# A change to a kernel

A Trainium2 kernel in raw Bass. Each change is traced through the code before it is run; then its result is given, and at the end why.

## The inputs

From the reference program:

~~~python
kernel_name = 'mk_hybrid_d1_jaxref_r4_1c4de5'
~~~

The reference program's inputs, by name, type and shape:

~~~text
L0_attn_a_x: float32 [1, 2048, 512]
L0_attn_a_w_project: float32 [1536, 512]
L0_attn_a_w_out: float32 [512, 512]
L0_attn_b_time_decay: float32 [512]
L0_attn_b_time_first: float32 [512]
L0_attn_b_time_mix_k: float32 [1, 1, 512]
L0_attn_b_time_mix_v: float32 [1, 1, 512]
L0_attn_b_time_mix_r: float32 [1, 1, 512]
L0_attn_b_key_w: float32 [512, 512]
L0_attn_b_value_w: float32 [512, 512]
L0_attn_b_receptance_w: float32 [512, 512]
L0_attn_b_output_w: float32 [512, 512]
L0_ffn_gate_w: float32 [512, 32]
L0_ffn_w_gate: float32 [32, 512, 352]
L0_ffn_w_up: float32 [32, 512, 352]
L0_ffn_w_down: float32 [32, 352, 512]
L0_ffn_sw_gate: float32 [512, 704]
L0_ffn_sw_up: float32 [512, 704]
L0_ffn_sw_down: float32 [704, 512]
~~~

## The kernel

This version passes the check below. Parts that the changes do not touch are left out, as marked.

~~~python
from contextlib import ExitStack
import numpy as np
import concourse.bass as bass
from concourse import mybir
F32 = mybir.dt.float32
F32R = mybir.dt.float32r
BF16 = mybir.dt.bfloat16
I32 = mybir.dt.int32
U32 = mybir.dt.uint32
ALU = mybir.AluOpType
ACT = mybir.ActivationFunctionType
AX = mybir.AxisListType
P = 128
T = 2048
D = 512
KD = D // P
NT = T // P
BT = 4
NB = NT // BT
BW = BT * P
NH = 16
HD = D // NH
# ... lines 23 to 25 left out
class Chain:
    def __init__(self, eng, sem):
        self.eng, self.sem, self.n = eng, sem, 0
    def step(self, instruction):
        instruction.then_inc(self.sem, 1)
        self.n += 1
    def wait(self):
        self.eng.wait_ge(self.sem, self.n)
    def link(self, instruction):
        self.step(instruction)
        self.wait()
# ... lines 37 to 39 left out
    def sem(self, name):
        self.sems.append(self.nc.alloc_semaphore(name=name))
        return self.sems[-1]
# ... lines 43 to 50 left out
class Norm:
# ... lines 52 to 62 left out
    def vector_stats(self, chain, b, x):
        v = chain.eng
        for t in range(BT):
            chain.step(v.bn_stats(self.stats[:, b, t, :], x[:, t, :]))
        chain.wait()
        for t in range(BT):
            chain.step(v.bn_aggr(self.mean_var[:, b, t, :], self.stats[:, b, t, :]))
        chain.wait()
        v.tensor_scalar(self.var[:, b, :], self.mean_var[:, b, :, 1], EPS, None, ALU.add).then_inc(self.var_ready, 1)
# ... lines 72 to 74 left out
    def vector_rstd(self, chain, b):
        v = chain.eng
        v.wait_ge(self.std_ready, b + 1)
        chain.link(v.reciprocal(self.r0[:, b, :], self.std[:, b, :]))
        chain.link(v.tensor_tensor(self.half[:, b, :], self.r0[:, b, :], self.r0[:, b, :], ALU.mult))
        chain.link(v.tensor_tensor(self.half[:, b, :], self.half[:, b, :], self.var[:, b, :], ALU.mult))
        chain.link(v.tensor_scalar(self.half[:, b, :], self.half[:, b, :], -0.5, 1.5, ALU.mult, ALU.add))
        chain.link(v.tensor_tensor(self.rstd[:, b, :], self.r0[:, b, :], self.half[:, b, :], ALU.mult))
    def vector_normalize(self, v, b, t, out, x):
        return v.tensor_scalar(out, x, self.mean_var[:, b, t, 0:1], self.rstd[:, b, t:t + 1],
                               ALU.subtract, ALU.mult)
# ... lines 86 to 90 left out
def stage_qkv(k, x, wqkv, ident, values, qk_hi, qk_lo):
    nc = k.nc
    with ExitStack() as s:
        def sb(name, shape, dt=F32):
            return s.enter_context(nc.sbuf_tensor(name, shape, dt))
# ... lines 96 to 103 left out
        p_turn = s.enter_context(nc.psum_tensor("a_p_turn", [P, 2, BW], F32))
# ... lines 105 to 109 left out
        steps = k.sem("a_vector_steps")
# ... lines 111 to 115 left out
        lo_ready = k.sem("a_lo_ready")
# ... lines 117 to 121 left out
        with nc.Block() as block:
            @block.sync
            def _(sp):
# ... lines 125 to 128 left out
                for b in range(NB):
                    for c in range(NQK):
# ... lines 131 to 133 left out
                        sp.wait_ge(lo_ready, n + 1)
# ... lines 135 to 141 left out
            def _(act):
                for b in range(NB):
                    norm.scalar_root(act, b)
                for b in range(NB):
                    for i in range(PER):
                        n = b * PER + i
                        act.wait_ge(product, n + 1)
                        if i < NQK:
# ... lines 150 to 152 left out
                            act.activation(hi[:, q % NS, :], p_mm[:, n % 4, :], ACT.Copy).then_inc(hi_ready, 1)
                        else:
                            t = b * BT + i - NQK
                            act.activation(values[:, t, :], p_mm[:, n % 4, :], ACT.Copy).then_inc(v_ready, 1)
            @block.vector
            def _(v):
                chain = Chain(v, steps)
# ... lines 160 to 169 left out
                for b in range(NB):
                    for c in range(NQK):
# ... lines 172 to 175 left out
                        v.tensor_tensor(lo[:, q % NS, :], p_mm[:, (b * PER + c) % 4, :], hi[:, q % NS, :].bitcast(F32), ALU.subtract).then_inc(lo_ready, 1)
            @block.tensor
            def _(pe):
# ... lines 179 to 189 left out
                for b in range(NB):
                    pe.wait_ge(xT_ready, (b + 1) * KD)
                    for i in range(PER):
                        n = b * PER + i
                        if n >= 4:
                            f = n - 4
                            fb, fi = f // PER, f % PER
                            if fi < NQK:
                                pe.wait_ge(lo_ready, fb * NQK + fi + 1)
# ... lines 199 to 208 left out
                        m.then_inc(product, 1)
def stage_attention(k, ident, values, qk_hi, qk_lo, shift_rows, heads_out):
    nc = k.nc
# ... lines 212 to 237 stand in the diff
        zeros_b = sb("b_zeros", [P, P], BF16)
        part_max = sb("b_part_max", [P, NT, 2])
        neg_max = sb("b_neg_max", [P, NT])
        shift = sb("b_shift", [P, 2, NT])
        shift_t = sb("b_shift_t", [2 * NT, P])
        out_t = sb("b_out_t", [KV, 2, BW])
        recip = sb("b_recip", [P, BT, 1])
        p_rows = s.enter_context(nc.psum_tensor("b_p_rows", [P, NROWB, UW], F32))
        p_cols = s.enter_context(nc.psum_tensor("b_p_cols", [P, NCOL, BW], F32))
        p_out = s.enter_context(nc.psum_tensor("b_p_out", [P, BW], F32))
        p_turn = s.enter_context(nc.psum_tensor("b_p_turn", [P, BW], F32))
        turned_out = p_turn[:, 0:BT * KV].rearrange("p (t c) -> p t c", t=BT)
        turned_shift = p_turn[0:2 * NT, BT * KV:BT * KV + P]
# ... lines 251 to 257 stand in the diff
        shift_ready = k.sem("b_shift_ready")
        shift_turned = k.sem("b_shift_turned")
        shift_copied = k.sem("b_shift_copied")
        shift_stored = k.sem("b_shift_stored")
        shift_loaded = k.sem("b_shift_loaded")
        cols_ready = k.sem("b_cols_ready")
        probs_ready = k.sem("b_probs_ready")
        probs_free = k.sem("b_probs_free")
        out_free = k.sem("b_out_free")
        out_turned = k.sem("b_out_turned")
# ... lines 268 to 273 stand in the diff
                chain = Chain(pool, blank)
                for i in range(2):
                    chain.link(pool.memset(k_stack[i][NPART:P, :].bitcast(F32), 1.0))
# ... lines 277 to 283 stand in the diff
                pool.affine_select(out=mask[:], in_=zeros_b[:], compare_op=ALU.is_ge, fill=MASKED,
# ... lines 285 to 290 stand in the diff
                def load_stacks(head, i):
                    for part, (q, kk) in enumerate(((qk_hi, qk_hi), (qk_hi, qk_lo), (qk_lo, qk_hi))):
                        dst = slice(part * HD, (part + 1) * HD)
                        sp.dma_start(q_stack[i][dst, :].bitcast(F32), q[bass.ds(head * HD, HD), :]).then_inc(loaded[i], 16)
                        sp.dma_start(k_stack[i][dst, :].bitcast(F32), kk[bass.ds(head * HD + D, HD), :]).then_inc(loaded[i], 16)
# ... lines 296 to 304 left out
                with sp.Fori(0, NH // 2) as r:
                    for i in range(2):
                        n = r * 2 + i
                        move_shift(n + 1, 1 - i)
                        sp.wait_ge(probs_free, (n + 1) * NSTEP + NPROB)
                        load_stacks((n + 2) % NH, i)
                for i in range(2):
                    sp.wait_ge(loaded[i], (NH // 2 + 1) * LOADED)
            @block.scalar
# ... lines 314 to 344 stand in the diff
                def reduce_unit(n, u):
                    t, half = units[u]
                    w = min((t + 1) * P - half * UW, UW)
                    v.wait_ge(rows_ready, n * NU + u + 1)
                    v.tensor_reduce(part_max[:, t, half:half + 1], p_rows[:, u % NROWB, 0:w], AX.X, ALU.max).then_inc(rows_free, 1)
                def head_shift(n):
                    v.wait_ge(rows_free, (n + 1) * NU + NROWB)
                    v.tensor_reduce(neg_max[:], part_max[:], AX.X, ALU.max, negate=True).then_inc(chain_max, 1)
                    v.wait_ge(chain_max, n * 2 + 1)
                    v.tensor_copy(shift[:, 0, :].bitcast(F32R), neg_max[:]).then_inc(chain_max, 1)
                    v.wait_ge(chain_max, n * 2 + 2)
# ... lines 356 to 364 stand in the diff
                for u in range(NU):
                    reduce_unit(0, u)
                head_shift(0)
                with v.Fori(0, NH // 2) as r:
                    for i in range(2):
                        n = r * 2 + i
# ... lines 371 to 379 stand in the diff
                pe.wait_ge(const, N_CONST)
                pe.sem_inc(probs_free, NPROB)
                def rows_unit(n, i, u):
                    t, half = units[u]
                    w = min((t + 1) * P - half * UW, UW)
                    pe.wait_ge(rows_free, n * NU + u + 1)
                    for c in range(0, w, BW):
                        cw = min(BW, w - c)
                        diagonal = half * UW + c + cw == (t + 1) * P
                        mm = pe.matmul(p_rows[:, u % NROWB, c:c + cw], q_stack[i][0:NPART, t * P:(t + 1) * P],
                                       k_stack[i][0:NPART, half * UW + c:half * UW + c + cw], start=True, stop=not diagonal)
                        if diagonal:
                            mm = pe.matmul(p_rows[:, u % NROWB, c + cw - P:c + cw], ident_b[:], mask[:], start=False, stop=True)
# ... lines 393 to 403 stand in the diff
                        mm = pe.matmul(p_cols[:, m % NCOL, 0:P], ident_b[:], mask_t[:], start=False, stop=True)
                    mm.then_inc(cols_ready, 1)
                def products(n, i, m):
                    j, kt = steps[m]
# ... lines 408 to 416 stand in the diff
                    for t in range(BT):
                        mm = pe.transpose(turned_out[:, t, :], out_t[:, j % 2, t * P:(t + 1) * P], ident[0:KV, 0:KV])
                    mm.then_inc(out_turned, 1)
                pe.wait_ge(loaded[0], LOADED)
                for u in range(NU):
                    rows_unit(0, 0, u)
                turn_shift(0)
                with pe.Fori(0, NH // 2) as r:
                    for i in range(2):
                        n = r * 2 + i
                        pe.wait_ge(shift_loaded, (n + 1) * 16)
                        pe.wait_ge(v_head_ready, n + 1)
                        for m in range(NSTEP):
                            scores(n, i, m)
                            if m == FIRST:
# ... lines 432 to 443 stand in the diff
    nc = k.nc
    with ExitStack() as s:
        def sb(name, shape, dt=F32):
            return s.enter_context(nc.sbuf_tensor(name, shape, dt))
        w = sb("c_w", [P, KD, D])
        heads_t = sb("c_heads_t", [P, 2, KD, P])
        p_turn = s.enter_context(nc.psum_tensor("c_p_turn", [P, 2, KD, P], F32))
# ... lines 451 to 454 left out
        with nc.Block() as block:
# ... lines 456 to 460 left out
            def _(act):
                for t in range(NT):
# ... lines 463 to 465 left out
                    act.activation(heads_t[:, t % 2, :, :], p_turn[:, t % 2, :, :], ACT.Copy).then_inc(turned_copied, 1)
            @block.vector
            def _(v):
                v.wait_ge(x_loaded, 16)
                for t in range(NT):
                    v.wait_ge(product, t + 1)
                    v.tensor_tensor(resid[:, t, :], p_mm[:, t % 2, :], resid[:, t, :], ALU.add).then_inc(added, 1)
# ... lines 473 to 512 left out
class Dispatch:
    def __init__(self, k, scope, name):
        def sb(what, shape, dt):
            return scope.enter_context(k.nc.sbuf_tensor(f"{name}_{what}", shape, dt))
# ... lines 517 to 522 left out
def stage_router(k, name, ident, resid, gate_w, shared_up, shared_down, xn_rows, acc_rows, disp):
    nc = k.nc
    with ExitStack() as s:
        def sb(what, shape, dt=F32):
            return s.enter_context(nc.sbuf_tensor(f"{name}_{what}", shape, dt))
# ... lines 528 to 590 left out
        def sem(what):
            return k.sem(f"{name}_{what}")
        w_loaded, gate_loaded = sem("w_loaded"), sem("gate_loaded")
        consts, pool_steps, steps = sem("consts"), sem("pool_steps"), sem("vector_steps")
# ... lines 595 to 607 left out
        with nc.Block() as block:
# ... lines 609 to 629 left out
            def _(pool):
# ... lines 631 to 645 left out
                for b in range(NB):
                    for f in range(NF):
# ... lines 648 to 653 left out
                        pool.tensor_tensor(hidden[0:z, b % 2, f, :], act_gate[0:z, n % NG, :], up[0:z, n % NG, :], ALU.mult).then_inc(hidden_ready, 1)
                    for i in range(BT):
# ... lines 656 to 659 left out
                        pool.tensor_tensor(acc[:, t % 2, :], down[:, t % 2, :], resid[:, t, :], ALU.add).then_inc(acc_ready, 1)
            @block.scalar
            def _(act):
# ... lines 663 to 665 left out
                act.activation(score[:], top[:, :, 0:TOPK], ACT.Exp, scale=-1.0).then_inc(exp_ready, 1)
                for b in range(NB):
                    for f in range(NF):
# ... lines 669 to 675 left out
                        act.activation(up[0:z, n % NG, :], p_mm[0:z, 2 * (n % 2) + 1, :], ACT.Copy).then_inc(up_copied, 1)
                    for i in range(BT):
# ... lines 678 to 681 left out
                        act.activation(down[:, t % 2, :], p_down[:], ACT.Copy).then_inc(down_copied, 1)
            @block.vector
            def _(v):
                chain = Chain(v, steps)
# ... lines 686 to 701 left out
                for g in range(GROUPS):
                    rival = group_max[:, :, g:g + 1]
                    if g > 0:
                        chain.step(v.tensor_tensor(beaten[:, :, 0:g], rival.to_broadcast([P, NT, g]), group_max[:, :, 0:g], ALU.is_gt))
                    if g < GROUPS - 1:
                        chain.step(v.tensor_tensor(beaten[:, :, g + 1:GROUPS], rival.to_broadcast([P, NT, GROUPS - 1 - g]),
                                                   group_max[:, :, g + 1:GROUPS], ALU.is_ge))
                    chain.link(v.memset(beaten[:, :, g:g + 1], 0.0))
                    chain.link(v.tensor_tensor(rank[:], rank[:], beaten[:], ALU.add))
                chain.link(v.tensor_scalar(penalty[:], rank[:], GROUPS_KEPT - 0.5, LOWEST, ALU.is_gt, ALU.mult))
                chain.link(v.tensor_tensor(masked[:].rearrange("p t (g e) -> p t g e", g=GROUPS),
                                           logits[:].rearrange("p t (g e) -> p t g e", g=GROUPS),
                                           penalty[:].unsqueeze(3).to_broadcast([P, NT, GROUPS, EPG]), ALU.add))
# ... lines 715 to 717 left out
                for t in range(NT):
                    chain.step(v.max_index(top_id[:, t, :], top[:, t, :], masked[:, t, :]))
                chain.wait()
                chain.link(v.tensor_copy(top_idf[:], top_id[:]))
                for kk in range(TOPK):
                    chain.step(v.tensor_tensor(chosen[:, kk, :, :], iota_e[:].unsqueeze(1).to_broadcast([P, NT, E]),
                                               top_idf[:, :, kk:kk + 1].to_broadcast([P, NT, E]), ALU.is_equal))
                chain.wait()
                chain.link(v.tensor_tensor(taken[:], chosen[:, 0], chosen[:, 1], ALU.add))
                for kk in range(2, TOPK):
                    chain.link(v.tensor_tensor(taken[:], taken[:], chosen[:, kk], ALU.add))
                v.tensor_copy(taken_b[:], taken[:].rearrange("p t e -> p (t e)")).then_inc(taken_ready, 1)
                v.wait_ge(exp_ready, 1)
                chain.link(v.tensor_scalar(score[:], score[:], 1.0, None, ALU.add))
                chain.link(v.reciprocal(score[:], score[:]))
                chain.link(v.tensor_reduce(score_sum[:], score[:], AX.X, ALU.add))
                chain.link(v.reciprocal(score_sum[:], score_sum[:]))
                chain.link(v.tensor_tensor(weight[:], score[:], score_sum[:].unsqueeze(2).to_broadcast([P, NT, TOPK]), ALU.mult))
# ... lines 736 to 756 left out
                for n, (kk, t) in enumerate(hots):
# ... lines 758 to 761 left out
                    v.tensor_scalar(tile_hot[:, r, 0, :], iota_p[:], tile_of[:, kk, t:t + 1], token1[:, t:t + 1], ALU.is_equal, ALU.mult).then_inc(hot_ready, 1)
                    v.tensor_scalar(tile_hot[:, r, 1, :], iota_p[:], tile_of[:, kk, t:t + 1], weight[:, t, kk:kk + 1], ALU.is_equal, ALU.mult).then_inc(hot_ready, 1)
# ... lines 764 to 770 left out
                chain.step(v.tensor_scalar(disp.row_ids[:, 0:TILES], unfilled[:], -1.0, None, ALU.add))
                chain.link(v.tensor_scalar(ended[:], end[:], own_p[:], None, ALU.is_le))
                chain.link(v.tensor_reduce(of_tile[:, 0:1], ended[:], AX.X, ALU.add))
                chain.link(v.tensor_scalar(of_tile[:, 0:1], of_tile[:, 0:1], float(E - 1), None, ALU.min))
                chain.link(v.tensor_scalar(third_i[:], of_tile[:, 0:1], 171.0, None, ALU.mult))
                chain.link(v.tensor_scalar(third_i[:], third_i[:], 9, None, ALU.arith_shift_right))
                chain.link(v.tensor_copy(third_f[:], third_i[:]))
                chain.link(v.scalar_tensor_tensor(of_tile[:, 1:2], third_f[:], -float(SLOTS), of_tile[:, 0:1], ALU.mult, ALU.add))
                v.tensor_scalar(of_tile[:, 1:2], of_tile[:, 1:2], float(WORDS), None, ALU.mult).then_inc(column_ready, 1)
                v.wait_ge(row_ready, 1)
                chain.step(v.tensor_copy(disp.tile_expert[:, 0:TILES], p_table[0:1, 0:TILES]))
                chain.step(v.tensor_copy(disp.tile_slot[:, 0:TILES], p_table[0:1, TILES:2 * TILES]))
                chain.step(v.memset(disp.tile_expert[:, TILES:], 0))
                chain.step(v.memset(disp.tile_slot[:, TILES:], 0))
                chain.step(v.memset(disp.release[:], 1))
                chain.wait()
                assert PER_TURN == 4
                chain.link(v.tensor_scalar(disp.n_turns[:], end[0:1, E - 1:E], PER_TURN - 2.0, None, ALU.add))
                chain.link(v.tensor_scalar(disp.n_turns[:], disp.n_turns[:], 2, None, ALU.arith_shift_right))
                chain.link(v.tensor_scalar(disp.release[:, SLOTS:E], end[0:1, 0:E - SLOTS], 1.0, None, ALU.add))
# ... lines 791 to 850 left out
def stage_experts(k, name, ident, up_w, down_w, xn_rows, acc_rows, disp):
    nc = k.nc
    with ExitStack() as s:
        def sb(what, shape, dt=F32):
            return s.enter_context(nc.sbuf_tensor(f"{name}_{what}", shape, dt))
# ... lines 856 to 864 left out
        p_turn = s.enter_context(nc.psum_tensor(f"{name}_p_turn", [P, KD, P], F32))
# ... lines 866 to 869 left out
        def sem(what):
            return k.sem(f"{name}_{what}")
        consts, loaded, gathered, turned, rows_ready = sem("consts"), sem("loaded"), [sem(f"gathered{i}") for i in range(2)], sem("turned"), sem("rows_ready")
        products_ready, gate_ready, hidden_ready, hidden_turned, hidden_copied = sem("products_ready"), sem("gate_ready"), sem("hidden_ready"), sem("hidden_turned"), sem("hidden_copied")
        tiles_done, y_ready, y_free, added = sem("tiles_done"), sem("y_ready"), sem("y_free"), sem("added")
# ... lines 875 to 877 left out
        def number(eng, ap, most):
            return eng.value_load(ap, min_val=0, max_val=most)
        def turns(eng):
            return number(eng, disp.n_turns[0:1, 0:1], MAX_TURNS)
        with nc.Block() as block:
            @block.sync
            def _(sp):
                with sp.Fori(0, E) as e:
                    sp.wait_ge(tiles_done, number(sp, disp.release[0:1, bass.ds(e, 1)], TILES))
                    sp.sem_inc(slot_free, 1)
                    at = (e % SLOTS) * WORDS
                    sp.dma_start(ring[:, bass.ds(at, UP)], up_w[bass.ds(e, 1), :, :].rearrange("e p w -> (e p) w")).then_inc(loaded, 16)
                    sp.dma_start(ring[:, bass.ds(at + UP, (MC - 1) * D)].rearrange("p (c d) -> p c d", d=D),
                                 down_w[bass.ds(e, 1), 0:(MC - 1) * P, :].rearrange("e (c p) d -> p (e c) d", p=P)).then_inc(loaded, 16)
                    sp.dma_start(ring[0:MTAIL, bass.ds(at + UP + (MC - 1) * D, D)],
                                 down_w[bass.ds(e, 1), (MC - 1) * P:M, :].rearrange("e p d -> (e p) d")).then_inc(loaded, 16)
# ... lines 894 to 896 left out
            def _(pool):
                def gather(t, i):
                    pool.tensor_copy(ids_in[:, i:i + 1], disp.row_ids[:, bass.ds(t, 1)]).then_inc(ids_in_ready, 1)
                    pool.wait_ge(ids_in_ready, t + 1)
                    pool.sem_inc(gather_order, 1)
                    pool.indirect_dma_start(out=rows_in[:, i, :], out_offset=None, in_=xn_rows,
                                            in_offset=bass.IndirectOffsetOnAxis(ap=ids_in[:, i:i + 1].bitcast(U32), axis=0)).then_inc(gathered[i], 16)
                def add(t, i):
                    if not isinstance(t, int):
                        pool.wait_ge(added, t * 16)
                        pool.sem_inc(y_free, 1)
                    pool.tensor_copy(ids_out[:, i:i + 1], disp.row_ids[:, bass.ds(t, 1)]).then_inc(ids_out_ready, 1)
                    pool.wait_ge(ids_out_ready, t + 1)
                    pool.wait_ge(y_ready, t + 1)
                    pool.sem_inc(add_order, 1)
                    pool.indirect_dma_start(out=acc_rows, out_offset=bass.IndirectOffsetOnAxis(ap=ids_out[:, i:i + 1].bitcast(U32), axis=0),
                                            in_=y[:, i, :], in_offset=None, compute_op=ALU.add).then_inc(added, 16)
# ... lines 914 to 922 left out
                add(0, 0)
                with pool.Fori(0, MAX_TURNS) as r:
                    with pool.If(r < n_turns):
                        for q in range(PER_TURN):
# ... lines 927 to 929 left out
                            add(t, 1 - i)
# ... lines 931 to 937 left out
            def _(act):
                def copy_rows(t, i):
                    act.wait_ge(turned, t + 1)
                    act.activation(rows_t[:, i, :, :], p_turn[:], ACT.Copy).then_inc(rows_ready, 1)
# ... lines 942 to 944 left out
                def scale_y(t, i):
                    act.wait_ge(tiles_done, t + 2)
                    act.wait_ge(y_free, t + 1)
                    act.activation(y[:, i, :], p_y[:, i, :], ACT.Copy, scale=disp.row_weights[:, bass.ds(t, 1)]).then_inc(y_ready, 1)
# ... lines 949 to 952 left out
                with act.Fori(0, MAX_TURNS) as r:
# ... lines 954 to 962 left out
            def _(v):
                def multiply(t, i):
                    v.wait_ge(gate_ready, t + 1)
                    v.wait_ge(products_ready, 2 * t + 2)
                    v.tensor_tensor(hidden[:, i, 0:M], gate[:, i, :], p_up[:, i, 0:M], ALU.mult).then_inc(hidden_ready, 1)
# ... lines 968 to 974 left out
                with v.Fori(0, MAX_TURNS) as r:
# ... lines 976 to 981 left out
            def _(pe):
# ... lines 983 to 987 left out
                def up(t, i):
                    expert = number(pe, disp.tile_expert[0:1, bass.ds(t, 1)], E - 1)
                    at = number(pe, disp.tile_slot[0:1, bass.ds(t, 1)], (SLOTS - 1) * WORDS)
                    pe.wait_ge(loaded, (expert + 1) * LOADED)
                    pe.wait_ge(rows_ready, t + 1)
                    for g, p_g in enumerate((p_gate, p_up)):
                        for c in range(KD):
                            m = pe.matmul(p_g[:, i, 0:M], rows_t[:, i, c, :], ring[:, bass.ds(at + (c * 2 + g) * M, M)],
# ... lines 996 to 1002 left out
                def down(t, i):
                    at = number(pe, disp.tile_slot[0:1, bass.ds(t, 1)], (SLOTS - 1) * WORDS) + UP
                    pe.wait_ge(hidden_copied, t + 1)
                    for c in range(MC):
                        z = P if c < MC - 1 else MTAIL
                        m = pe.matmul(p_y[:, i, :], hidden_t[0:z, i, c, :], ring[0:z, bass.ds(at + c * D, D)],
# ... lines 1009 to 1016 left out
                with pe.Fori(0, MAX_TURNS) as r:
# ... lines 1018 to 1028 left out
def stage_rwkv(k, ident, x_rows, mixes, decay, first, w_kvr, w_out, out_rows):
    nc = k.nc
    K_, V_, R_ = range(3)
    with ExitStack() as s:
        def sb(what, shape, dt=F32):
            return s.enter_context(nc.sbuf_tensor(f"r_{what}", shape, dt))
# ... lines 1035 to 1045 left out
        pp = sb("pp", [P, KD, BW + 1])
        aa = sb("aa", [P, KD, BW + 1])
        bb = sb("bb", [P, KD, BW + 1])
# ... lines 1049 to 1051 left out
        peak = sb("peak", [P, KD, BW])
        e1 = sb("e1", [P, KD, BW])
        e2 = sb("e2", [P, KD, BW])
# ... lines 1055 to 1057 left out
        p_turn = s.enter_context(nc.psum_tensor("r_p_turn", [P, 2, BW], F32))
        p_mm = s.enter_context(nc.psum_tensor("r_p_mm", [P, 4, BW], F32))
        p_out = s.enter_context(nc.psum_tensor("r_p_out", [P, 2, D], F32))
        def sem(what):
            return k.sem(f"r_{what}")
        x_loaded, vec_loaded, w_loaded, wo_loaded = sem("x_loaded"), sem("vec_loaded"), sem("w_loaded"), sem("wo_loaded")
# ... lines 1064 to 1070 stand in the diff
        out_stored = [sem(f"out_stored{i}") for i in range(2)]
        x_tiles, out_tiles = rows(x_rows), rows(out_rows)
        NPROD = 3 * KD
        with nc.Block() as block:
# ... lines 1075 to 1096 left out
            def _(pool):
                chain = Chain(pool, pool_steps)
                for b in range(NB):
                    kb, vb = kvr[:, K_, b % 2], kvr[:, V_, b % 2]
# ... lines 1101 to 1108 stand in the diff
                    pool.wait_ge(scans_done, (b + 1) * 2 * KD)
# ... lines 1110 to 1118 stand in the diff
                def scale_mixes(b, j):
                    n = b * 3 + j
                    act.wait_ge(xT_ready, (b + 1) * (KD + 1))
                    if n >= NMIX:
                        act.wait_ge(product, (n - NMIX + 1) * KD)
                    for c in range(KD):
                        act.activation(mixed[:, n % NMIX, c, :], xT[:, b % 2, c, 1:BW + 1], ACT.Copy,
                                       scale=mix[:, j, c:c + 1]).then_inc(scaled, 1)
                def copy_products(b, j):
                    for c in range(KD):
                        n = b * NPROD + j * KD + c
                        act.wait_ge(product, n + 1)
                        if b >= 2 and c == 0:
                            act.wait_ge(y_ready, b - 1)
                        act.activation(kvr[:, j, b % 2, c, :], p_mm[:, n % 4, :], ACT.Exp if j == R_ else ACT.Copy,
                                       scale=-1.0 if j == R_ else 1.0).then_inc(copied, 1)
                def weights(b):
                    act.wait_ge(keep_exponent, (b + 1) * KD)
                    act.activation(keep[:], keep[:], ACT.Exp).then_inc(weights_ready, 1)
# ... lines 1138 to 1145 stand in the diff
                act.wait_ge(vec_loaded, 48)
                act.activation(w[:], w[:], ACT.Exp).then_inc(w_exp, 1)
                scale_mixes(0, K_)
                scale_mixes(0, V_)
# ... lines 1150 to 1168 left out
            def _(v):
                chain = Chain(v, steps)
# ... lines 1171 to 1184 left out
                def finish_mix(b, j):
                    n = b * 3 + j
                    for c in range(KD):
                        v.wait_ge(scaled, n * KD + c + 1)
                        v.scalar_tensor_tensor(mixed[:, n % NMIX, c, :], xT[:, b % 2, c, 0:BW], mix1[:, j, c:c + 1],
                                               mixed[:, n % NMIX, c, :], ALU.mult, ALU.add).then_inc(mixed_ready, 1)
                def recurrence_1(b):
                    kb = kvr[:, K_, b % 2]
                    if b == 0:
                        chain.step(v.memset(pp[:, :, 0:1], NEG))
# ... lines 1195 to 1201 stand in the diff
                    v.wait_ge(copied, b * NPROD + KD)
                    for c in range(KD):
                        v.tensor_tensor_scan(pp[:, c, 1:BW + 1], w[:, c:c + 1].to_broadcast([P, BW]), kb[:, c, :], pp[:, c, 0:1],
                                             ALU.add, ALU.max).then_inc(pp_ready, 1)
                    v.wait_ge(pp_ready, (b + 1) * KD)
                    if b >= 1:
                        v.wait_ge(y_ready, b)
                    for c in range(KD):
# ... lines 1210 to 1215 stand in the diff
                        v.tensor_tensor_scan(bb[:, c, 1:BW + 1], keep[:, c, :], take[:, c, :], bb[:, c, 0:1], ALU.mult, ALU.add).then_inc(scans_done, 1)
                    v.wait_ge(ev_ready, b + 1)
# ... lines 1218 to 1228 stand in the diff
                def add_out(b):
                    for t in range(b * BT, (b + 1) * BT):
                        v.wait_ge(out_ready, t + 1)
                        v.wait_ge(x_add_loaded[t % 2], 16 * (t // 2 + 1))
                        v.tensor_tensor(x_add[:, t % 2, :], p_out[:, t % 2, :], x_add[:, t % 2, :], ALU.add).then_inc(out_added, 1)
                front(0)
                v.wait_ge(w_exp, 1)
                chain.step(v.tensor_scalar(w[:], w[:], -1.0, None, ALU.mult))
                chain.step(v.tensor_scalar(mix1[:], mix[:], -1.0, 1.0, ALU.mult, ALU.add))
                chain.wait()
                finish_mix(0, K_)
                finish_mix(0, V_)
                for b in range(NB + 1):
                    if b < NB:
# ... lines 1243 to 1248 stand in the diff
                        finish_mix(b + 1, K_)
                    if b >= 1:
                        recurrence_2(b - 1)
                    if b + 1 < NB:
# ... lines 1253 to 1259 stand in the diff
                    pe.wait_ge(normed, (b + 1) * BT)
                    for c in range(KD):
                        n = b * KD + c
# ... lines 1263 to 1277 left out
                def output(b):
                    pe.wait_ge(y_ready, b + 1)
                    for i in range(BT):
                        t = b * BT + i
                        if t >= 2:
                            pe.wait_ge(out_added, t - 1)
                        for c in range(KD):
                            m = pe.matmul(p_out[:, t % 2, :], y[:, c, i * P:(i + 1) * P], wo[:, c, :], start=(c == 0), stop=(c == KD - 1))
                        m.then_inc(out_ready, 1)
                turn(0)
                pe.wait_ge(w_loaded, 16)
                pe.wait_ge(wo_loaded, 16)
                for b in range(NB):
# ... lines 1291 to 1300 stand in the diff
def lay_ffn(inputs):
    a = {n: np.asarray(inputs["L0_ffn_" + n]) for n in ("gate_w", "w_gate", "w_up", "w_down", "sw_gate", "sw_up", "sw_down")}
    pair = np.stack([a["w_gate"], a["w_up"]], 2)
# ... lines 1304 to 1326 left out
def build(nc, x, w_project, w_attn_out, gate_w, shared_up, shared_down, expert_up, expert_down,
          mixes, decay, first, w_kvr, w_rwkv_out, out):
    x2, out2 = x.rearrange("b t d -> (b t) d"), out.rearrange("b t d -> (b t) d")
    with ExitStack() as ctx:
# ... lines 1331 to 1333 left out
        ident = ctx.enter_context(nc.sbuf_tensor("ident", [P, P], F32))[:]
# ... lines 1335 to 1346 left out
        def attention(resid):
            with ExitStack() as s:
                values = s.enter_context(nc.sbuf_tensor("values", [P, NT, D], F32))
                stage_qkv(k, x2, w_project, ident, values, qk_hi, qk_lo)
                k.end_stage()
                heads = s.enter_context(nc.sbuf_tensor("heads", [P, NT, D], F32))
                stage_attention(k, ident, values, qk_hi, qk_lo, shift_rows, heads)
# ... lines 1354 to 1397 left out
~~~

## The check

Each version is built for the chip and then run in the instruction-level simulator with its race detector on. The run must end, and the outputs must be finite and agree with the reference within bounds. A version can fail by a data race, a semaphore race, a deadlock, NaN or inf, wrong values, a read of memory that it has not written, or a refusal by the build. The simulator fills memory that was never written with NaN and refuses most reads of bytes that still belong to an earlier tile.

## Change 1, to the kernel above

~~~diff
--- before.py
+++ after.py
@@ -212,26 +212,30 @@
     SCALE = HD ** -0.5
     NPART = 3 * HD
     NROW = NPART + 2
-    HV = HD + 1
+    HV = 2 * HD + 1
     KV = 3 * HD
     UW = 2 * BW
     units = [(t, u) for t in range(NT) for u in range(-(-(t + 1) * P // UW))]
     steps = [(j, kt) for j in range(NB) for kt in range((j + 1) * BT)]
     last_step = [m for m, (j, kt) in enumerate(steps) if kt == (j + 1) * BT - 1]
     NU, NSTEP = len(units), len(steps)
-    NPROB, NCOL, NROWB = 4, 2, 2
+    NPROB, NCOL, NROWB = 8, 2, 2
+    LAG = 3
     assert NSTEP % NPROB == 0 and NSTEP % NCOL == 0 and NU % NROWB == 0
-    FIRST, SPARE = 6, 6
+    FIRST, SPARE = 6, 8
     unit_at = [FIRST + n * (NSTEP - FIRST - SPARE) // NU for n in range(NU)]
     units_of = lambda m: [n for n in range(NU) if unit_at[n] == m]
-    turn_at = {last_step[j] + 3: j for j in range(NB - 1)}
+    turn_at = {last_step[j] + LAG + 3: j for j in range(NB - 1)}
     with ExitStack() as s:
         def sb(name, shape, dt=F32):
             return s.enter_context(nc.sbuf_tensor(name, shape, dt))
         q_stack = [sb(f"b_q_stack{i}", [P, T], F32R) for i in range(2)]
         k_stack = [sb(f"b_k_stack{i}", [P, T], F32R) for i in range(2)]
-        v_head = [sb(f"b_v_head{i}", [P, NT, HV]) for i in range(2)]
+        v_head = [sb(f"b_v_head{i}", [P, NT, HV], F32R) for i in range(2)]
         probs = sb("b_probs", [P, NPROB, BW])
+        probs_hi = sb("b_probs_hi", [P, NPROB, BW], F32R)
+        probs_lo = sb("b_probs_lo", [P, NPROB, BW], F32R)
+        head_sum = sb("b_head_sum", [P, BT, HD])
         mask = sb("b_mask", [P, P], BF16)
         mask_t = sb("b_mask_t", [P, P], BF16)
         ident_b = sb("b_ident", [P, P], BF16)
@@ -251,7 +255,9 @@
         blank = k.sem("b_blank")
         const = k.sem("b_const_ready")
         loaded = [k.sem(f"b_stack_loaded{i}") for i in range(2)]
-        v_head_ready = k.sem("b_v_head_ready")
+        v_hi_ready, v_head_ready = k.sem("b_v_hi_ready"), k.sem("b_v_head_ready")
+        lo_ready = [k.sem("b_lo_ready_even"), k.sem("b_lo_ready_odd")]
+        summed = k.sem("b_summed")
         rows_ready = k.sem("b_rows_ready")
         rows_free = k.sem("b_rows_free")
         chain_max = k.sem("b_max_steps")
@@ -268,6 +274,14 @@
         turned_free = k.sem("b_turned_free")
         recip_ready = k.sem("b_recip_ready")
         LOADED = 6 * 16
+        def width(m):
+            j, kt = steps[m]
+            return BW - max(kt - j * BT, 0) * P
+        def take_low_probs(eng, n, m):
+            q, w = m % NPROB, width(m)
+            eng.wait_ge(probs_ready, n * NSTEP + m + 1)
+            eng.tensor_tensor(probs_lo[:, q, 0:w], probs[:, q, 0:w], probs_hi[:, q, 0:w].bitcast(F32),
+                              ALU.subtract).then_inc(lo_ready[m % 2], 1)
         with nc.Block() as block:
             @block.gpsimd
             def _(pool):
@@ -277,7 +291,7 @@
                 chain.link(pool.memset(out_t[:], 0.0))
                 chain.link(pool.memset(zeros_b[:], 0.0))
                 for i in range(2):
-                    pool.memset(v_head[i][:, :, HD:HV], 1.0).then_inc(const, 1)
+                    pool.memset(v_head[i][:, :, 2 * HD:HV].bitcast(F32), 1.0).then_inc(const, 1)
                 pool.memset(part_max[:], LOWEST).then_inc(const, 1)
                 pool.affine_select(out=ident_b[:], in_=zeros_b[:], compare_op=ALU.not_equal, fill=1.0,
                                    base=0, pattern=[[-1, P]], channel_multiplier=1).then_inc(const, 1)
@@ -285,6 +299,19 @@
                                    base=0, pattern=[[-1, P]], channel_multiplier=1).then_inc(const, 1)
                 pool.affine_select(out=mask_t[:], in_=zeros_b[:], compare_op=ALU.is_ge, fill=MASKED,
                                    base=0, pattern=[[1, P]], channel_multiplier=-1).then_inc(const, 1)
+                def take_low_values(n, i):
+                    pool.wait_ge(v_hi_ready, n + 1)
+                    pool.tensor_tensor(v_head[i][:, :, HD:2 * HD], values[:, :, bass.ds((n % NH) * HD, HD)],
+                                       v_head[i][:, :, 0:HD].bitcast(F32), ALU.subtract).then_inc(v_head_ready, 1)
+                take_low_values(0, 0)
+                with pool.Fori(0, NH // 2) as r:
+                    for i in range(2):
+                        n = r * 2 + i
+                        for m in range(NSTEP):
+                            if m % 2 == 1:
+                                take_low_probs(pool, n, m)
+                            if m == NPROB:
+                                take_low_values(n + 1, 1 - i)
             N_CONST = 6
             @block.sync
             def _(sp):
@@ -314,31 +341,32 @@
             def _(act):
                 act.wait_ge(const, N_CONST)
                 def take_values(n, i):
-                    act.activation(v_head[i][:, :, 0:HD], values[:, :, bass.ds((n % NH) * HD, HD)], ACT.Copy).then_inc(v_head_ready, 1)
+                    act.activation(v_head[i][:, :, 0:HD], values[:, :, bass.ds((n % NH) * HD, HD)], ACT.Copy).then_inc(v_hi_ready, 1)
                 def copy_shift(n):
                     act.wait_ge(shift_turned, n + 1)
                     act.activation(shift_t[:], turned_shift, ACT.Copy).then_inc(shift_copied, 1)
+                def copy_out(n, j):
+                    act.wait_ge(probs_free, n * NSTEP + last_step[j] + 1 + NPROB)
+                    act.activation(out_t[0:HV, j % 2, :], p_out[0:HV, :], ACT.Copy).then_inc(out_free, 1)
                 act.sem_inc(out_free, 1)
                 take_values(0, 0)
                 copy_shift(0)
                 with act.Fori(0, NH // 2) as r:
                     for i in range(2):
                         n = r * 2 + i
-                        for m, (j, kt) in enumerate(steps):
-                            w = BW - max(kt - j * BT, 0) * P
+                        for m in range(NSTEP):
+                            if m - LAG - 1 in last_step:
+                                copy_out(n, last_step.index(m - LAG - 1))
+                            q, w = m % NPROB, width(m)
                             act.wait_ge(cols_ready, n * NSTEP + m + 1)
                             act.wait_ge(probs_free, n * NSTEP + m + 1)
-                            act.activation(probs[:, m % NPROB, 0:w], p_cols[:, m % NCOL, 0:w], ACT.Exp,
-                                           scale=SCALE).then_inc(probs_ready, 1)
+                            act.activation(probs[:, q, 0:w], p_cols[:, m % NCOL, 0:w], ACT.Exp, scale=SCALE)
+                            act.activation(probs_hi[:, q, 0:w], p_cols[:, m % NCOL, 0:w], ACT.Exp, scale=SCALE).then_inc(probs_ready, 1)
                             if m == NPROB - 1:
                                 take_values(n + 1, 1 - i)
-                            if m - 1 in last_step:
-                                jj = last_step.index(m - 1)
-                                act.wait_ge(probs_free, n * NSTEP + m + NPROB)
-                                act.activation(out_t[0:HV, jj % 2, :], p_out[0:HV, :], ACT.Copy).then_inc(out_free, 1)
-                        act.wait_ge(probs_free, (n + 1) * NSTEP + NPROB)
-                        act.activation(out_t[0:HV, (NB - 1) % 2, :], p_out[0:HV, :], ACT.Copy).then_inc(out_free, 1)
-                        copy_shift(n + 1)
+                            if m == NSTEP - 2:
+                                copy_shift(n + 1)
+                        copy_out(n, NB - 1)
             @block.vector
             def _(v):
                 v.wait_ge(const, N_CONST)
@@ -356,9 +384,13 @@
                     v.tensor_tensor(shift[:, 1, :], neg_max[:], shift[:, 0, :], ALU.subtract).then_inc(shift_ready, 1)
                 def head_out(n, j):
                     v.wait_ge(out_turned, n * NB + j + 1)
-                    v.reciprocal(recip[:], turned_out[:, :, HD:HV]).then_inc(recip_ready, 1)
+                    v.reciprocal(recip[:], turned_out[:, :, 2 * HD:HV]).then_inc(recip_ready, 1)
+                    v.tensor_copy(head_sum[:], turned_out[:, :, HD:2 * HD]).then_inc(summed, 1)
+                    v.wait_ge(summed, (n * NB + j) * 2 + 1)
+                    v.tensor_tensor(head_sum[:], head_sum[:], turned_out[:, :, 0:HD], ALU.add).then_inc(summed, 1)
+                    v.wait_ge(summed, (n * NB + j) * 2 + 2)
                     v.wait_ge(recip_ready, n * NB + j + 1)
-                    v.tensor_tensor(heads_out[:, j * BT:(j + 1) * BT, bass.ds(n * HD, HD)], turned_out[:, :, 0:HD],
+                    v.tensor_tensor(heads_out[:, j * BT:(j + 1) * BT, bass.ds(n * HD, HD)], head_sum[:],
                                     recip[:].to_broadcast([P, BT, HD]), ALU.mult).then_inc(turned_free, 1)
                 v.sem_inc(rows_free, NROWB)
                 v.sem_inc(turned_free, 1)
@@ -371,9 +403,12 @@
                         for m in range(NSTEP):
                             for u in units_of(m):
                                 reduce_unit(n + 1, u)
+                            if m % 2 == 0:
+                                take_low_probs(v, n, m)
+                            if m == unit_at[NU - 1] + 1:
+                                head_shift(n + 1)
                             if m in turn_at:
                                 head_out(n, turn_at[m])
-                        head_shift(n + 1)
                         head_out(n, NB - 1)
             @block.tensor
             def _(pe):
@@ -393,11 +428,13 @@
                     mm.then_inc(rows_ready, 1)
                 def turn_shift(n):
                     pe.wait_ge(shift_ready, n + 1)
-                    pe.wait_ge(turned_free, n * NB if not isinstance(n, int) else 1)
+                    pe.wait_ge(turned_free, 1 if isinstance(n, int) else n * NB)
                     pe.transpose(turned_shift, shift[:].rearrange("p a t -> p (a t)"), ident).then_inc(shift_turned, 1)
                 def scores(n, i, m):
                     j, kt = steps[m]
                     d = max(kt - j * BT, 0) * P
+                    if m >= NCOL:
+                        pe.wait_ge(probs_ready, n * NSTEP + m - NCOL + 1)
                     mm = pe.matmul(p_cols[:, m % NCOL, 0:BW - d], k_stack[i][0:NROW, kt * P:(kt + 1) * P],
                                    q_stack[i][0:NROW, j * BW + d:(j + 1) * BW], start=True, stop=kt < j * BT)
                     if kt >= j * BT:
@@ -408,9 +445,11 @@
                     d = max(kt - j * BT, 0) * P
                     if kt == 0:
                         pe.wait_ge(out_free, n * NB + j + 1)
-                    pe.wait_ge(probs_ready, n * NSTEP + m + 1)
-                    pe.matmul(p_out[0:HV, d:BW], v_head[i][:, kt, :], probs[:, m % NPROB, 0:BW - d],
-                              start=(kt == 0), stop=(m in last_step)).then_inc(probs_free, 1)
+                    pe.wait_ge(lo_ready[m % 2], n * (NSTEP // 2) + m // 2 + 1)
+                    for part in (probs_hi, probs_lo):
+                        mm = pe.matmul(p_out[0:HV, d:BW], v_head[i][:, kt, :], part[:, m % NPROB, 0:BW - d],
+                                       start=(kt == 0 and part is probs_hi), stop=(m in last_step and part is probs_lo))
+                    mm.then_inc(probs_free, 1)
                 def turn_out(n, j):
                     pe.wait_ge(out_free, n * NB + j + 2)
                     pe.wait_ge(turned_free, n * NB + j + 1)
@@ -432,12 +471,14 @@
                                 pe.wait_ge(loaded[1 - i], (r + 1 + i) * LOADED)
                             for u in units_of(m):
                                 rows_unit(n + 1, 1 - i, u)
-                            if m > 0:
-                                products(n, i, m - 1)
+                            if m >= LAG:
+                                products(n, i, m - LAG)
+                            if m == NSTEP - 3:
+                                turn_shift(n + 1)
                             if m in turn_at:
                                 turn_out(n, turn_at[m])
-                        products(n, i, NSTEP - 1)
-                        turn_shift(n + 1)
+                        for m in range(NSTEP - LAG, NSTEP):
+                            products(n, i, m)
                         pe.wait_ge(shift_copied, n + 2)
                         turn_out(n, NB - 1)
 def stage_attn_out(k, x, wo, ident, heads, resid):
@@ -1064,7 +1105,7 @@
         steps, w_exp, normed, turned, xT_ready = sem("vector_steps"), sem("w_exp"), sem("normed"), sem("turned"), sem("xT_ready")
         scaled, mixed_ready, product, copied = sem("scaled"), sem("mixed_ready"), sem("product"), sem("copied")
         pp_ready, keep_exponent, peak_ready = sem("pp_ready"), sem("keep_exponent"), sem("peak_ready")
-        take_exponent, e_exponents, ev_ready, weights_ready, e_ready = sem("take_exponent"), sem("e_exponents"), sem("ev_ready"), sem("weights_ready"), sem("e_ready")
+        take_exponent, e1_exponent, e2_exponent, ev_ready, weights_ready, e_ready = sem("take_exponent"), sem("e1_exponent"), sem("e2_exponent"), sem("ev_ready"), sem("weights_ready"), sem("e_ready")
         scans_done, fraction_ready, y_ready, pool_steps = sem("scans_done"), sem("fraction_ready"), sem("y_ready"), sem("pool_steps")
         out_ready, out_added = sem("out_ready"), sem("out_added")
         x_add_loaded = [sem(f"x_add_loaded{i}") for i in range(2)]
@@ -1101,8 +1142,9 @@
                     pool.wait_ge(pp_ready, (b + 1) * KD)
                     pool.tensor_tensor(take[:], kb, pp[:, :, 1:BW + 1], ALU.subtract).then_inc(take_exponent, 1)
                     pool.wait_ge(peak_ready, (b + 1) * KD)
-                    pool.tensor_tensor(e1[:], pp[:, :, 0:BW], peak[:], ALU.subtract).then_inc(e_exponents, 1)
-                    pool.tensor_tensor(e2[:], kb, peak[:], ALU.subtract).then_inc(e_exponents, 1)
+                    if b >= 1:
+                        pool.wait_ge(y_ready, b)
+                    pool.tensor_tensor(e2[:], kb, peak[:], ALU.subtract).then_inc(e2_exponent, 1)
                     pool.wait_ge(weights_ready, 2 * (b + 1))
                     pool.wait_ge(copied, b * NPROD + 2 * KD)
                     pool.tensor_tensor(ev[:], take[:], vb, ALU.mult).then_inc(ev_ready, 1)
@@ -1110,9 +1152,7 @@
                     pool.wait_ge(e_ready, (b + 1) * (KD + 1))
                     chain.step(pool.tensor_tensor(keep[:], e1[:], aa[:, :, 0:BW], ALU.mult))
                     chain.step(pool.tensor_tensor(ev[:], e2[:], vb, ALU.mult))
-                    chain.step(pool.tensor_tensor(peak[:], e1[:], bb[:, :, 0:BW], ALU.mult))
                     chain.wait()
-                    pool.tensor_tensor(peak[:], peak[:], e2[:], ALU.add).then_inc(fraction_ready, 1)
                     pool.tensor_tensor(keep[:], keep[:], ev[:], ALU.add).then_inc(fraction_ready, 1)
             @block.scalar
             def _(act):
@@ -1138,8 +1178,9 @@
                     act.wait_ge(take_exponent, b + 1)
                     act.activation(take[:], take[:], ACT.Exp).then_inc(weights_ready, 1)
                 def e_weights(b):
-                    act.wait_ge(e_exponents, 2 * (b + 1))
+                    act.wait_ge(e1_exponent, b + 1)
                     act.activation(e1[:], e1[:], ACT.Exp).then_inc(e_ready, 1)
+                    act.wait_ge(e2_exponent, b + 1)
                     for c in range(KD):
                         act.activation(e2[:, c, :], e2[:, c, :], ACT.Exp, bias=u[:, c:c + 1]).then_inc(e_ready, 1)
                 norm.scalar_root(act, 0)
@@ -1195,7 +1236,7 @@
                         chain.step(v.memset(aa[:, :, 0:1], 0.0))
                         chain.step(v.memset(bb[:, :, 0:1], 0.0))
                     else:
-                        v.wait_ge(fraction_ready, 2 * b)
+                        v.wait_ge(fraction_ready, b)
                         for carry in (pp, aa, bb):
                             chain.step(v.tensor_copy(carry[:, :, 0:1], carry[:, :, BW:BW + 1]))
                     chain.wait()
@@ -1210,6 +1251,8 @@
                         v.scalar_tensor_tensor(peak[:, c, :], kb[:, c, :], u[:, c:c + 1], pp[:, c, 0:BW], ALU.add, ALU.max).then_inc(peak_ready, 1)
                     for c in range(KD):
                         v.scalar_tensor_tensor(keep[:, c, :], pp[:, c, 0:BW], w[:, c:c + 1], pp[:, c, 1:BW + 1], ALU.add, ALU.subtract).then_inc(keep_exponent, 1)
+                    v.wait_ge(peak_ready, (b + 1) * KD)
+                    v.tensor_tensor(e1[:], pp[:, :, 0:BW], peak[:], ALU.subtract).then_inc(e1_exponent, 1)
                 def recurrence_2(b):
                     v.wait_ge(weights_ready, 2 * (b + 1))
                     for c in range(KD):
@@ -1218,11 +1261,15 @@
                     for c in range(KD):
                         v.tensor_tensor_scan(aa[:, c, 1:BW + 1], keep[:, c, :], ev[:, c, :], aa[:, c, 0:1], ALU.mult, ALU.add).then_inc(scans_done, 1)
                 def recurrence_3(b):
-                    v.wait_ge(fraction_ready, 2 * b + 1)
+                    v.wait_ge(scans_done, (2 * b + 1) * KD)
+                    v.wait_ge(e_ready, (b + 1) * (KD + 1))
+                    v.wait_ge(e2_exponent, b + 1)
+                    chain.link(v.tensor_tensor(peak[:], e1[:], bb[:, :, 0:BW], ALU.mult))
+                    chain.link(v.tensor_tensor(peak[:], peak[:], e2[:], ALU.add))
                     v.wait_ge(copied, (b + 1) * NPROD)
                     chain.link(v.scalar_tensor_tensor(peak[:], kvr[:, R_, b % 2], 1.0, peak[:], ALU.add, ALU.mult))
                     chain.link(v.reciprocal(peak[:], peak[:]))
-                    v.wait_ge(fraction_ready, 2 * b + 2)
+                    v.wait_ge(fraction_ready, b + 1)
                     if b >= 1:
                         v.wait_ge(out_ready, b * BT)
                     v.tensor_tensor(y[:], keep[:], peak[:], ALU.mult).then_inc(y_ready, 1)
@@ -1243,6 +1290,8 @@
                         finish_mix(b, R_)
                     if b + 1 < NB:
                         front(b + 1)
+                    if b >= 2:
+                        add_out(b - 2)
                     if b >= 1:
                         recurrence_1(b - 1)
                     if b + 1 < NB:
@@ -1253,7 +1302,7 @@
                         finish_mix(b + 1, V_)
                     if b >= 1:
                         recurrence_3(b - 1)
-                        add_out(b - 1)
+                add_out(NB - 1)
             @block.tensor
             def _(pe):
                 def turn(b):
@@ -1291,10 +1340,11 @@
                     project(b, K_)
                     if b + 1 < NB:
                         turn(b + 1)
+                    if b >= 2:
+                        output(b - 2)
                     project(b, V_)
                     project(b, R_)
-                    if b >= 1:
-                        output(b - 1)
+                output(NB - 2)
                 output(NB - 1)
 def on_partitions(w):
     return np.ascontiguousarray(w.reshape(-1, P, w.shape[-1]).transpose(1, 0, 2))
~~~

### Trace

1. The hunks, in order.
 - Attention constants: HV 33→65, NPROB 4→8, LAG=3, SPARE 8, `turn_at` shifted. `v_head` becomes F32R; `probs_hi`, `probs_lo`, `head_sum` are new.
 - Semaphores `v_hi_ready`, two `lo_ready`, `summed`; helper `take_low_probs`.
 - Pool: ones column at 64, `take_low_values`, odd-step low parts.
 - ACT: two Exp per step, `copy_out` moved, `copy_shift` at m=38.
 - DVE: `head_out` sums two halves, even-step low parts, `head_shift` moved.
 - PE: `turn_shift` guard, `probs_ready` wait in `scores`, two-part `products` lagging by 3, `turn_shift` at m=37.
 - RWKV: `e_exponents` split in two; e1 subtraction and fraction denominator move Pool→DVE; `fraction_ready` one per block; `output`/`add_out` delayed.

2. Constants. NSTEP=4+8+12+16=40, divisible by 8 and 2. NU=8+16=24. `last_step`=[3,11,23,39], so `turn_at`={9:0,17:1,29:2}. `unit_at[n]`=6+26n//24, no two equal, last 6+24=30; `head_shift` runs at m=31. All below 40.

3. Space. PSUM is unchanged: p_rows 4 banks, p_cols 2, p_out 1, p_turn 1 = 8. `turned_out` still uses KV=96, and HV=65 fits. SBUF in this stage: stacks 32768, v_head 2·16·65·4=8320, three probs buffers 49152, out_t 4096, smaller tiles about 2.4 KB; values and heads 65536. That is about 162 KB; a further 32 KB residual would still fit in about 208 KiB. Outer allocations are left out.

4. `v_head` bytes. ACT writes columns 0:32 and increments `v_hi_ready`; Pool waits n+1, writes 32:64, increments `v_head_ready`; the memset fills 64 and counts in N_CONST=6 (2+1+3). PE waits `const` and `v_head_ready` n+1. Is the refill for head n+1 early? ACT does it after step 7, having waited `probs_free` ≥ 40n+8; with the initial 8 that means all 40n earlier products are done. Pool follows through `v_hi_ready`. Closed.

5. `probs` slots. At step m ACT waits `probs_free` ≥ 40n+m+1, so product m−8 is done; that product waited `lo_ready`, so the reader of `probs` is also done. DVE takes even m, Pool odd m; 8 is even, so each slot has one writer engine. PE waits `lo_ready[m%2]` ≥ 20n+m//2+1: m=0 gives 1 of even, m=39 gives 20 of odd. Each semaphore has a single incrementing engine. Closed.

6. `act.activation(probs[:, q, 0:w], ...)` carries no increment; the next one, `probs_hi`, increments `probs_ready`. Does that cover the first write? The two follow on one engine, and the Trainium skill's PSUM page says the ScalarE queue is strict FIFO, with an engine-attached update firing on completion. The second streams the same w elements behind the first, so its completion follows the first's. That the detector counts this is likely rather than printed; a residual risk.

7. `p_cols`. `scores(m)` now waits `probs_ready` ≥ 40n+m−1, so ACT finished step m−2, the same slot. For m=0,1 no wait is printed, but PE has passed the previous head's products 38 and 39, whose low parts waited for ACT steps 38 and 39. Closed.

8. `p_out` and `out_t`. `copy_out(n,0)` sits before ACT step 7 and waits 40n+4+8, i.e. product 3, which PE issues at m=6. Product 4 at PE m=7 waits `out_free` ≥ 4n+2, met by that copy. For j=2: copy before step 27, product 23 at PE m=26, product 24 at m=27. PE at m=27 first needs only ACT step 25. No cycle. The last copy waits for product 39, which follows PE's loop; `turn_out(n,3)` wants 4n+5. `out_t[j%2]` is rewritten at j+2, well after its `turn_out` in PE order (j=0: m=9 against step 27). Closed.

9. `p_turn` bank. `turn_shift(n+1)` at m=37 waits `turned_free` ≥ 4n+4 = 1+4n+3, so `head_out(n,2)` is finished, and `shift_ready` n+2, from DVE m=31. DVE reaches 31 with rows units issued by m=30 and `probs_ready` through 30. ACT reads the shift after step 38 and increments `shift_copied` to n+2; PE waits for that before `turn_out(n,3)`. `head_out` at DVE m=29 waits PE's m=29 turn, which needs product 26 only for program order; its low part precedes. No bank overlap, no cycle.

10. `head_out`. DVE reads one PSUM input per instruction. The sum waits `summed` 2(4n+j)+1, then +2, so both read-after-write hazards are guarded. Columns 0:32 hold v_hi·p, 32:64 v_lo·p, 64 the sum; the PE start flag is set only for kt=0 with `probs_hi`, where d=0 covers the bank's width. Values are right.

11. Legality. F32R stationary [128,65] with moving widths 512, 384, 256 or 128; output partitions 0–64 start at 0. The odd 65 columns of F32R are new; the Trainium skill does not say that they are refused. Pool touches SBUF only.

12. RWKV e1. DVE writes e1 after `peak_ready` and `pp_ready`; its old reader on Pool (`keep`=e1·aa) is done because `recurrence_1` waits `fraction_ready` ≥ b, Pool's final add. ACT waits `e1_exponent` b+1. Closed. e2: Pool waits `y_ready` ≥ b before overwriting what DVE read in `recurrence_3(b-1)`. ACT counts still sum to KD+1 per block.

13. RWKV peak and denominator. `recurrence_3` writes `peak` after `e2_exponent` b+1, so Pool's read is over; bb is complete at `scans_done` (2b+1)·KD since the bb scans come first; `e_ready` (b+1)(KD+1) covers e1 and e2. The chain links order the in-place steps. Pool's single increment matches the waits b and b+1.

14. Delayed output. At b, PE runs project K, `turn(b+1)`, `output(b-2)`; DVE runs `front(b+1)`, then `add_out(b-2)`. `output(b-2)` needs `y_ready` b−1, from DVE trip b−1. `recurrence_3(b-1)` waits `out_ready` 4(b−1), given by output(b−2) already issued. At b=4 DVE adds block 2, matched by `output(NB-2)`; block 3 follows. Tile t waits `out_added` t−1, interleaved with `add_out`. Does some unprinted ACT or sync wait close a cycle? Those loop lines are left out; the printed ones show none.

15. Weighing. No fault follows from printed lines. The riskiest new access is DVE/Pool reading `probs` behind an increment on the later Exp, closed by ScalarE's FIFO order in step 6; next are the F32R width 65 and the unseen sync loop. The forecast is that the version passes.

Verdict before the run: it passes the check (chance of passing: 76 in 100).

### Result

The version passed the check.

## Why change 1 passed

A near version failed with a data race:

~~~text
PsumBankConflict: PSUM bank conflict (core 0): Activation READ(b_p_cols) and the earlier PE WRITE(b_p_cols) both use PSUM bank 4, partitions 0-31, and nothing orders them: the earlier instruction is PE instruction #319 and engine Activation is only synchronized with PE instructions through #315.
Prior Instruction I-2535 :  PE Matmult out=[dt.float32@b_p_cols_set:[[1024, 128], [1, 128]]] in=[dt.bfloat16@b_mask_t_set:[[128, 128], [1, 128]], dt.bfloat16@b_ident_set:[[128, 128], [1, 128]]] start_tensor_calc=False stop_tensor_calc=True tile_size=(128, 128) tile_position=(0, 0)  update:S[b_cols_ready]++1
[cut]
~~~

From that version to this one:

~~~diff
--- before.py
+++ after.py
@@ -434,4 +434,6 @@
                     j, kt = steps[m]
                     d = max(kt - j * BT, 0) * P
+                    if m >= NCOL:
+                        pe.wait_ge(probs_ready, n * NSTEP + m - NCOL + 1)
                     mm = pe.matmul(p_cols[:, m % NCOL, 0:BW - d], k_stack[i][0:NROW, kt * P:(kt + 1) * P],
                                    q_stack[i][0:NROW, j * BW + d:(j + 1) * BW], start=True, stop=kt < j * BT)
~~~

The place most likely to break is the reuse of the two `p_cols` banks. Before the change, PE ran `products(n, i, m - 1)` after `scores` in each step. Its `probs_ready` wait meant that `scores(m)` followed ACT's read of step m-2, which uses the same slot.

The change delays products by `LAG = 3` and makes them wait on `lo_ready`. When `scores(m)` is issued, the last product issued is m-4, whose `lo_ready` wait vouches only for ACT's step m-4. The added `pe.wait_ge(probs_ready, n * NSTEP + m - NCOL + 1)` restores the old threshold, 40n+m-1. The increment sits on the second Exp, after both reads. For m = 0 and 1 of a later head, the previous head's products 38 and 39 give the order.

The near version lacks exactly that wait. Its message names an Activation read of `b_p_cols` and PE write #319 in bank 4, with ACT synchronized with PE only through #315. With `p_rows` on four banks, bank 4 is likely slot 0, and the reader likely an Exp of an earlier even step still pending. The message and the Trainium skill's PSUM page give the deciding rule: two engines' accesses to one bank and quadrant must be ordered.

On a chip. No chip run of this version is shown, and a pass in the simulator leaves that open.

The trace in hindsight. The forecast was right. Step 7 decided it: `scores(m)` waits for "40n+m−1, so ACT finished step m−2, the same slot", and the near version's conflict appears when only that wait is absent. Its account of m = 0 and 1 also holds.

Two doubts are settled for the check: step 6, where the first Exp carries no increment of its own, and step 11, the F32R operand 65 columns wide. Step 14 left unprinted ACT and sync waits open, and the pass shows that they close no cycle. Step 3's space figure left out the outer allocations that are not printed; the pass shows that the whole fits.

To carry over. When a software pipeline's lag grows, recompute for each rotating PSUM slot which wait orders its next write after its last read, because a consumer moved later or waiting on another semaphore may have supplied that order.
